# A change to a kernel

A Trainium2 kernel in raw Bass for eight cores. Each change is traced through the code before it is run; then its result is given, and at the end why.

## The inputs

From the reference program:

~~~python
kernel_name = 'mk_seq_preln_d1_jaxref_1024_f5beac'
def setup_inputs(seed: int = 0):
    np.random.seed(seed)
    _w = jnp.asarray
    def _L0_attn_setup():
        import jax, jax.numpy as jnp
        import numpy as np
        HEADS = 16
        key = jax.random.key(seed)
        k0, k1, k2, k3 = jax.random.split(key, 4)
        B, S, E, D = (4, 2048, 1024, 64)
        return {'x': jax.random.normal(k0, (B, S, E), dtype=jnp.float32), 'Wq': jax.random.normal(k1, (E, D), dtype=jnp.float32) * E ** (-0.5), 'Wk': jax.random.normal(k2, (E, D), dtype=jnp.float32) * E ** (-0.5), 'Wv': jax.random.normal(k3, (E, D), dtype=jnp.float32) * E ** (-0.5)}
    _L0_attn_in = _L0_attn_setup()
    def _L0_ffn_setup():
        import jax, jax.numpy as jnp
        import numpy as np
        DIM = 1024
        def _reference_tuple_inner(x, W_r, W_k, W_v, mu_r, mu_k):
            B, T, C = x.shape
            x_prev = jnp.concatenate([jnp.zeros((B, 1, C), x.dtype), x[:, :-1, :]], axis=1)
            xr = mu_r * x + (1.0 - mu_r) * x_prev
            xk = mu_k * x + (1.0 - mu_k) * x_prev
            r = jax.nn.sigmoid(jnp.einsum('btc,dc->btd', xr, W_r))
            k = jnp.einsum('btc,dc->btd', xk, W_k)
            k_act = jnp.square(jax.nn.relu(k))
            out = r * jnp.einsum('btc,dc->btd', k_act, W_v)
            new_state = x[:, -1, :]
            return (out, new_state)
        key = jax.random.key(seed)
        ks = jax.random.split(key, 6)
        B, T, C = (8, 2048, DIM)
        x = jax.random.normal(ks[0], (B, T, C), dtype=jnp.float32)
        s = 1.0 / np.sqrt(C)
        W_r = jax.random.uniform(ks[1], (C, C), jnp.float32, -s, s)
        W_k = jax.random.uniform(ks[2], (C, C), jnp.float32, -s, s)
        W_v = jax.random.uniform(ks[3], (C, C), jnp.float32, -s, s)
        mu_r = jax.random.uniform(ks[4], (C,), jnp.float32)
        mu_k = jax.random.uniform(ks[5], (C,), jnp.float32)
        return {'x': x, 'W_r': W_r, 'W_k': W_k, 'W_v': W_v, 'mu_r': mu_r, 'mu_k': mu_k}
    _L0_ffn_in = _L0_ffn_setup()
    _d = {
        "L0_attn_x": _L0_attn_in["x"],
        "L0_attn_Wq": _L0_attn_in["Wq"],
        "L0_attn_Wk": _L0_attn_in["Wk"],
        "L0_attn_Wv": _L0_attn_in["Wv"],
        "L0_ffn_W_r": _L0_ffn_in["W_r"],
        "L0_ffn_W_k": _L0_ffn_in["W_k"],
        "L0_ffn_W_v": _L0_ffn_in["W_v"],
        "L0_ffn_mu_r": _L0_ffn_in["mu_r"],
        "L0_ffn_mu_k": _L0_ffn_in["mu_k"],
    }
    _x0 = _d["L0_attn_x"]
    _d["L0_attn_x"] = jax.random.normal(jax.random.fold_in(jax.random.key(seed), 1), (4, 4096, 1024), dtype=_x0.dtype)
    del _x0
    return _d
~~~

## The kernel

This version passes the check below. Parts that the changes do not touch are left out, as marked.

~~~python
import numpy as np
from contextlib import ExitStack
import concourse.bass as bass
import concourse.mybir as mybir
from concourse.bass_utils import run_bass_kernel_spmd
F32 = mybir.dt.float32
BF16 = mybir.dt.bfloat16
AF = mybir.ActivationFunctionType
ALU = mybir.AluOpType
AX = mybir.AxisListType
S = 4096
C = 1024
D = 64
CT = 8
KT = 32
TT = 32
TOWN = 16
EPS = 1e-5
RC = 1.0 / C
NPT = 8
NF2 = 20
FBLK = [1, 2, 3, 0]
LN2SEQ = [3] + list(range(4, 16)) + [0, 1, 2]
_PROGRAM_CACHE = {}
def unit_order():
    groups = [[], [], [], [], [], [], [], []]
    for kt in range(4):
        for n in range(4):
            groups[n].append((kt, 512 * n, 512))
    for kt in range(4, 8):
        groups[1].append((kt, 0, 1024))
    for kt in range(8, 12):
        groups[2].append((kt, 0, 1024))
    for kt in range(4, 12):
        groups[3].append((kt, 1024, 1024))
    for kt in range(12, 16):
        for i0 in (0, 1024):
            groups[3].append((kt, i0, 1024))
    for kt in range(16, 20):
        for i0 in (0, 1024):
            groups[4].append((kt, i0, 1024))
    for kt in range(16):
        groups[5].append((kt, 2048, 1024))
    for kt in range(16):
        groups[7].append((kt, 3072, 1024))
    for kt in range(16, 20):
        for i0 in (2048, 3072):
            groups[7].append((kt, i0, 1024))
    for kt in range(20, 32):
        for i0 in (0, 1024, 2048, 3072):
            groups[7].append((kt, i0, 1024))
    return groups
def build_program():
    nc = bass.Bass("TRN2", target_bir_lowering=False)
    x_in = nc.dram_tensor("x_in", [S, C], F32, kind="ExternalInput").ap()
    wqk_in = nc.dram_tensor("wqk_in", [128, 8 * 128], F32, kind="ExternalInput").ap()
    wv_in = nc.dram_tensor("wv_in", [128, 8 * D], F32, kind="ExternalInput").ap()
    wr_in = nc.dram_tensor("wr_in", [128, 8 * C], F32, kind="ExternalInput").ap()
    wk_in = nc.dram_tensor("wk_in", [128, 8 * C], F32, kind="ExternalInput").ap()
    wv2_in = nc.dram_tensor("wv2_in", [128, 8 * C], F32, kind="ExternalInput").ap()
    mu_in = nc.dram_tensor("mu_in", [128, 16], F32, kind="ExternalInput").ap()
    xh_in = nc.dram_tensor("xh_in", [128, 8], F32, kind="ExternalInput").ap()
    hmask_in = nc.dram_tensor("hmask_in", [128, 1], F32, kind="ExternalInput").ap()
    idsw_in = nc.dram_tensor("idsw_in", [128, 256], F32, kind="ExternalInput").ap()
    y_out = nc.dram_tensor("y_out", [2048, C], F32, kind="ExternalOutput").ap()
    groups = unit_order()
    units = [u for g in groups for u in g]
    NU = len(units)
# ... lines 69 to 75 left out
    for n, g in enumerate(groups):
        for u in g:
# ... lines 78 to 87 left out
            ps_after.append(cnt)
    f_of = [u % 2 if u < NF2 else (u - NF2 + 2) % 3 for u in range(NU)]
    f_prev = [max([p for p in range(u) if f_of[p] == f_of[u]], default=-1) for u in range(NU)]
    ctx = ExitStack()
    e = ctx.enter_context
    with ctx:
        idsw = e(nc.sbuf_tensor("idsw", [128, 256], BF16))
        identf = e(nc.sbuf_tensor("identf", [128, 128], F32))
        mu = e(nc.sbuf_tensor("mu", [128, 16], F32))
        hmask = e(nc.sbuf_tensor("hmask", [128, 1], F32))
        xh = e(nc.sbuf_tensor("xh", [128, 8], F32))
        onesf = e(nc.sbuf_tensor("onesf", [128, 128], F32))
        mhalf = e(nc.sbuf_tensor("mhalf", [128, 2], F32))
        dumb = e(nc.sbuf_tensor("dumb", [128, 4], F32))
        bnst = e(nc.sbuf_tensor("bnst", [128, 4, 12], F32))
        ag = e(nc.sbuf_tensor("ag", [128, TT, 2], F32))
        nmean = e(nc.sbuf_tensor("nmean", [128, TT], F32))
        vpe = e(nc.sbuf_tensor("vpe", [128, TT], F32))
        rstd = e(nc.sbuf_tensor("rstd", [128, TT], F32))
        so = e(nc.sbuf_tensor("so", [128, TOWN], F32))
        sp = e(nc.sbuf_tensor("sp", [128, TOWN], F32))
        mo = e(nc.sbuf_tensor("mo", [128, TOWN], F32))
        mean2 = e(nc.sbuf_tensor("mean2", [128, TOWN], F32))
        nmean2 = e(nc.sbuf_tensor("nmean2", [128, TOWN], F32))
        sm2 = e(nc.sbuf_tensor("sm2", [128, TOWN], F32))
        var2 = e(nc.sbuf_tensor("var2", [128, TOWN], F32))
        vpe2 = e(nc.sbuf_tensor("vpe2", [128, TOWN], F32))
        rstd2 = e(nc.sbuf_tensor("rstd2", [128, TOWN], F32))
        nmr2 = e(nc.sbuf_tensor("nmr2", [128, TOWN], F32))
        negm = e(nc.sbuf_tensor("negm", [128, KT], F32))
        ellp = e(nc.sbuf_tensor("ellp", [128, KT * 8], F32))
        ell = e(nc.sbuf_tensor("ell", [128, KT], F32))
        rell = e(nc.sbuf_tensor("rell", [128, KT], F32))
        hx = e(nc.sbuf_tensor("hx", [128, 16], F32))
        hs = e(nc.sbuf_tensor("hs", [128, 8], F32))
        hz = e(nc.sbuf_tensor("hz", [128, 8], F32))
        junkL = e(nc.sbuf_tensor("junkL", [128, 3, 1024 + KT], BF16))
        vs = e(nc.sbuf_tensor("vs", [128, KT * D], BF16))
        def opens(cms):
            return [cm.__enter__() for cm in cms]
        def closes(cms):
            for cm in reversed(cms):
                cm.__exit__(None, None, None)
        wqk_cm = [nc.sbuf_tensor("wqk", [128, 8, 128], BF16),
                  nc.sbuf_tensor("wv", [128, 8, D], BF16)]
        wqk, wv = opens(wqk_cm)
        closes(wqk_cm)
        xf_cm = [nc.sbuf_tensor("xf", [128, TOWN, D], F32)]
        xf, = [e(cm) for cm in xf_cm]
        p0_cm = [nc.sbuf_tensor("P0", [128, 16, 2048], BF16)]
        P0, = opens(p0_cm)
        closes(p0_cm)
        x1_cm = [nc.sbuf_tensor("x1", [128, TOWN, C], F32)]
        x1, = [e(cm) for cm in x1_cm]
        r1a_cm = [nc.sbuf_tensor("xst", [128, 8, C], F32),
                  nc.sbuf_tensor("zst", [128, 8, C], BF16),
                  nc.sbuf_tensor("zT", [128, 2, 8, 1024], BF16)]
        xst, zst, zT = opens(r1a_cm)
        closes(r1a_cm)
        r1b_cm = [nc.sbuf_tensor("wr", [128, 8, C], BF16),
                  nc.sbuf_tensor("wk", [128, 8, C], BF16),
                  nc.sbuf_tensor("wv2", [128, 8, C], BF16),
                  nc.sbuf_tensor("z1T", [128, 8, 1040], BF16),
                  nc.sbuf_tensor("xr", [128, 8, 512], BF16),
                  nc.sbuf_tensor("z1", [128, 2, C], BF16),
                  nc.sbuf_tensor("z1k", [128, C], BF16),
                  nc.sbuf_tensor("fill1", [128, 448], F32)]
        wr, wk, wv2, z1T, xr, z1, z1k, _f1 = [e(cm) for cm in r1b_cm]
        r2a_cm = [nc.sbuf_tensor("qk1", [128, S], BF16),
                  nc.sbuf_tensor("qk2", [128, S], BF16),
                  nc.sbuf_tensor("Prot", [128, 4, 2048], BF16),
                  nc.sbuf_tensor("junk", [128, 3, 1024], BF16),
                  nc.sbuf_tensor("vT", [128, 2, 512], BF16),
                  nc.sbuf_tensor("v_sb", [128, 4, 2, 4, D], BF16)]
        qk1, qk2, Prot, junk, vT, v_sb = opens(r2a_cm)
        closes(r2a_cm)
        r2b_cm = [nc.sbuf_tensor("dxk", [128, 2, 8, 512], BF16),
                  nc.sbuf_tensor("rr", [128, 4, C], BF16),
                  nc.sbuf_tensor("ka", [128, 8, 512], BF16),
                  nc.sbuf_tensor("tmp", [128, C], F32),
                  nc.sbuf_tensor("out_tok", [128, TOWN, D], F32),
                  nc.sbuf_tensor("rl", [128, 2, 1024], BF16)]
        dxk, rr, ka, tmp, out_tok, rl = [e(cm) for cm in r2b_cm]
        outT = tmp
        w8 = tmp[:, 0:512].rearrange("p (a d) -> p a d", d=D)
        F = [e(nc.psum_tensor(f"F{i}", [128, 1024], F32)) for i in range(2)]
        tx_cm = [nc.psum_tensor(f"tx{i}", [128, 8, 128], BF16) for i in range(2)]
        tx = opens(tx_cm)
        closes(tx_cm)
        F.append(e(nc.psum_tensor("F2", [128, 1024], F32)))
        tb_cm = [nc.psum_tensor(f"tb{i}", [128, 8, 128], BF16) for i in range(2)]
        tb = opens(tb_cm)
        closes(tb_cm)
        tf_cm = [nc.psum_tensor(f"tf{i}", [128, 512], F32) for i in range(2)]
        tf = opens(tf_cm)
        closes(tf_cm)
        acc = e(nc.psum_tensor("acc", [128, 1024], F32))
        sem = lambda name: e(nc.semaphore(name))
        D_ID = sem("D_ID")
        D_WQK = sem("D_WQK")
        D_WV = sem("D_WV")
        D_C = sem("D_C")
        D_X = [sem(f"D_X{s}") for s in range(8)]
        D_ZT = [sem(f"D_ZT{s}") for s in range(8)]
        D_R = [sem(f"D_R{t}") for t in range(TOWN)]
        D_WR = sem("D_WR")
        D_WK = sem("D_WK")
        D_WV2 = sem("D_WV2")
        D_T2 = [sem(f"D_T2{i}") for i in range(2)]
        D_Y = sem("D_Y")
        V_C = sem("V_C")
        V_ST = sem("V_ST")
        G_ST = sem("G_ST")
        G_Z = sem("G_Z")
        P_T = sem("P_T")
        A_T = sem("A_T")
        P_QK = sem("P_QK")
        V_QK = sem("V_QK")
        P_SW = sem("P_SW")
        V_SW = sem("V_SW")
        P_V = sem("P_V")
        V_V = sem("V_V")
        P_VT = sem("P_VT")
        V_VT = sem("V_VT")
        P_MX = sem("P_MX")
        V_MX = sem("V_MX")
        P_S = sem("P_S")
        A_EXP = sem("A_EXP")
        V_VS = sem("V_VS")
        P_O = sem("P_O")
        A_OT = sem("A_OT")
        V_OT = sem("V_OT")
        P_OTT = sem("P_OTT")
        A_TOK = sem("A_TOK")
        V_XF = sem("V_XF")
        V_X1 = sem("V_X1")
        V_ST2 = sem("V_ST2")
        R_ST2 = sem("R_ST2")
        V_NM = sem("V_NM")
        A_SD = sem("A_SD")
        A_Z1 = sem("A_Z1")
        P_T2 = sem("P_T2")
        A_T2 = sem("A_T2")
        G_C0 = sem("G_C0")
        V_D = sem("V_D")
        V_XR = sem("V_XR")
        V_XK = sem("V_XK")
        P_R = sem("P_R")
        A_SIG = sem("A_SIG")
        P_K = sem("P_K")
        A_RL = sem("A_RL")
        A_KA = sem("A_KA")
        P_F = sem("P_F")
        V_TMP = sem("V_TMP")
        V_Y = sem("V_Y")
        P_H = sem("P_H")
        V_H = sem("V_H")
        G_H = sem("G_H")
        block = e(nc.Block())
        def own_p(kt):
            return P0[:, kt, :] if kt < 16 else Prot[:, kt % 4, :]
        def vkt(kt):
            return v_sb[:, kt // 8, (kt // 4) % 2, kt % 4, :]
        c_blk = lambda q: 16 + 512 * (FBLK[q] % 2)
        xr_n = lambda q, j: min(j + 1, 3) if q == 0 else 2 * q + 2 + j // 2
        LN2GRP = [(3, 8), (8, 16), (0, 3)]
        ln2_grp = lambda t_: 0 if 3 <= t_ < 8 else 1 if t_ >= 8 else 2
        x1_n = lambda q, j: 2 + 4 * q + j
        NP2 = 5
        t2_n = lambda s: 16 * ((s - NP2) // 2 + 1)
        @block.sync
        def _(sy):
            def load_x(i):
                if i >= 8:
                    sy.wait_ge(G_Z, i - 7)
                sy.dma_start(out=xst[:, i % 8, :],
                             in_=x_in[i * 128:(i + 1) * 128, :]).then_inc(D_X[i % 8], 16)
            for i in range(8):
                load_x(i)
            sy.dma_start(out=identf[:, :], in_=idsw_in[:, 0:128]).then_inc(D_C, 16)
            sy.dma_start(out=mu[:, :], in_=mu_in).then_inc(D_C, 16)
            sy.dma_start(out=hmask[:, :], in_=hmask_in).then_inc(D_C, 16)
            sy.dma_start(out=xh[:, :], in_=xh_in).then_inc(D_C, 16)
            for i in range(TT):
                if i >= NPT:
                    sc = i // 8
                    sy.wait_ge(G_Z, i + 1)
                    if i % 8 == 0 and sc >= 2:
                        sy.wait_ge(P_QK, 2 * (sc - 2) + 2)
                        sy.wait_ge(P_V, 2 * (sc - 2) + 2)
                    sy.dma_start_transpose(
                        out=zT[:, sc % 2, :, (i % 8) * 128:(i % 8 + 1) * 128],
                        in_=zst[:, i % 8, :]).then_inc(D_ZT[i % 8], 16)
                if i + 8 < TT:
                    load_x(i + 8)
            for t_ in range(TOWN):
                sy.wait_ge(P_O, 4 * (t_ + 1))
                sy.dma_start(out=x1[:, t_, :],
                             in_=x_in[t_ * 128:(t_ + 1) * 128, :]).then_inc(D_R[t_], 16)
            for q in range(4):
                if q < 3:
                    for j in range(4):
                        s = x1_n(q + 1, j) - 1
                        t_ = LN2SEQ[s] if s < 16 else 3
                        c0 = 16 + 128 * (t_ % 8)
                        if s < 16:
                            sy.wait_ge(A_Z1, s + 1)
                        else:
                            sy.wait_ge(D_T2[s % 2], t2_n(s - 2))
                        sy.wait_ge(V_XK, q)
                        sy.dma_start_transpose(
                            out=z1T[:, :, c0:c0 + 128],
                            in_=z1[:, s % 2, :] if s < 16 else z1k[:, :]
                            ).then_inc(D_T2[s % 2], 16)
                for j in range(4):
                    t_ = 4 * FBLK[q] + j
                    for h in range(2 if 4 * q + j == 15 else 1):
                        cs = slice(512 * h, 512 * h + 512) if 4 * q + j == 15 else slice(0, C)
                        sy.wait_ge(V_Y, 4 * q + j + 1 + h)
                        sy.dma_start(out=y_out[t_ * 128:(t_ + 1) * 128, cs],
                                     in_=x1[:, t_, cs]).then_inc(D_Y, 16)
            sy.wait_ge(D_Y, 16 * (TOWN + 1))
        @block.gpsimd
        def _(g):
            g.dma_start(out=idsw[:, :], in_=idsw_in).then_inc(D_ID, 16)
            g.wait_ge(D_X[1], 16)
            g.dma_start(out=wqk[:, :, :].rearrange("p a b -> p (a b)"),
                        in_=wqk_in).then_inc(D_WQK, 16)
            g.wait_ge(V_C, 2)
            def scale(a, w, n):
                g.wait_ge(V_ST, 3 * (a + w))
                g.tensor_scalar(nmean[:, a:a + w], ag[:, a:a + w, 0], -1.0, None,
                                ALU.mult).then_inc(G_ST, 1)
                g.tensor_scalar(vpe[:, a:a + w], ag[:, a:a + w, 1], EPS, None,
                                ALU.add).then_inc(G_ST, 1)
                g.wait_ge(G_ST, 3 * n + 2)
                g.tensor_tensor(rstd[:, a:a + w], vpe[:, a:a + w],
                                bass.AP(mhalf, 0, [[2, 128], [0, w]]),
                                ALU.pow).then_inc(G_ST, 1)
                g.wait_ge(G_ST, 3 * n + 3)
            def apply(i):
                if NPT <= i - 8:
                    g.wait_ge(D_ZT[i % 8], 16 * (i // 8 - 1))
                elif i >= 8:
                    g.wait_ge(P_T, i - 7)
                g.tensor_scalar(zst[:, i % 8, :], xst[:, i % 8, :],
                                nmean[:, i:i + 1], rstd[:, i:i + 1],
                                ALU.add, ALU.mult).then_inc(G_Z, 1)
            for h in range(4):
                scale(2 * h, 2, h)
                apply(2 * h)
                apply(2 * h + 1)
                if h == 1:
                    g.dma_start(out=wv[:, :, :].rearrange("p a b -> p (a b)"),
                                in_=wv_in).then_inc(D_WV, 16)
            for n in range(2, 8):
                scale(4 * n, 4, n + 2)
                for i in range(4 * n, 4 * n + 4):
                    apply(i)
            g.wait_ge(G_Z, TT)
            for i in range(TT - 8, TT):
                g.wait_ge(D_ZT[i % 8], 16 * (i // 8))
            g.dma_start(out=wr[:, :, :].rearrange("p a b -> p (a b)"),
                        in_=wr_in).then_inc(D_WR, 16)
            g.dma_start(out=wk[:, :, :].rearrange("p a b -> p (a b)"),
                        in_=wk_in).then_inc(D_WK, 16)
            g.dma_start(out=wv2[:, :, :].rearrange("p a b -> p (a b)"),
                        in_=wv2_in).then_inc(D_WV2, 16)
            for i in (1, 2):
                a, b = LN2GRP[i]
                g.wait_ge(V_ST2, 11 * i + 11)
                g.wait_ge(R_ST2, i)
                g.tensor_tensor(rstd2[:, a:b], vpe2[:, a:b],
                                bass.AP(mhalf, 0, [[2, 128], [0, b - a]]),
                                ALU.pow).then_inc(R_ST2, 1)
            g.wait_ge(A_T2, 5)
            g.wait_ge(V_XK, 1)
            g.tensor_copy(z1T[:, :, 15:16], z1T[:, :, 1039:1040]).then_inc(G_C0, 1)
            g.wait_ge(V_H, 7)
            g.tensor_tensor(hs[:, 4:5], hs[:, 3:4], mhalf[:, 0:1], ALU.pow).then_inc(G_H, 1)
        @block.vector
        def _(v):
            v.memset(mhalf[:, :], -0.5).then_inc(V_C, 1)
            v.memset(onesf[:, :], 1.0).then_inc(V_C, 1)
            v.memset(dumb[:, :], 0.0).then_inc(V_C, 1)
            def stats_a(i):
                v.wait_ge(D_X[i % 8], 16 * (i // 8 + 1))
                v.bn_stats(bnst[:, i % 4, 0:6], xst[:, i % 8, 0:512]).then_inc(V_ST, 1)
            def stats_b(i):
                v.bn_stats(bnst[:, i % 4, 6:12], xst[:, i % 8, 512:1024]).then_inc(V_ST, 1)
                v.wait_ge(V_ST, 3 * i + 2)
                v.bn_aggr(ag[:, i, :], bnst[:, i % 4, :]).then_inc(V_ST, 1)
            def stats(i):
                stats_a(i)
                stats_b(i)
            def qk_evac(n):
                v.wait_ge(P_QK, n + 1)
                v.tensor_copy(qk1[:, n * 512:(n + 1) * 512], tf[0][:, :]).then_inc(V_QK, 1)
            def sw_evac(n):
                v.wait_ge(P_SW, n + 1)
                v.tensor_copy(qk2[:, n * 512:(n + 1) * 512], tf[1][:, :]).then_inc(V_SW, 1)
            def v_evac(sc):
                v.wait_ge(P_V, 2 * sc + 2)
                v.tensor_copy(vT[:, sc % 2, :], tf[1][:, :]).then_inc(V_V, 1)
            def vt_evac(sc):
                v.wait_ge(P_VT, sc + 1)
                v.tensor_copy(v_sb[:, sc, :, :, :],
                              tb[1][:, 0:4, :].rearrange("p m (h d) -> p h m d", d=D)
                              ).then_inc(V_VT, 1)
            def mx(n):
                v.wait_ge(P_MX, n + 1)
                v.reduce_max(negm[:, 4 * n:4 * n + 4],
                             tf[0][:, :].rearrange("p (a b) -> p a b", b=128),
                             axis=AX.X, negate=True).then_inc(V_MX, 1)
            for i in range(9):
                stats(i)
            qk_evac(0)
            stats_a(9)
            sw_evac(0)
            stats_b(9)
            mx(0)
            for i in range(10, 14):
                stats(i)
            qk_evac(1)
            stats_a(14)
            sw_evac(1)
            mx(1)
            stats_b(14)
            stats(15)
            v_evac(0)
            vt_evac(0)
            qk_evac(2)
            stats_a(16)
            sw_evac(2)
            mx(2)
            stats_b(16)
            stats(17)
            qk_evac(3)
            stats_a(18)
            sw_evac(3)
            mx(3)
            stats_b(18)
            stats(19)
            stats(20)
            stats(21)
            v_evac(1)
            stats(22)
            vt_evac(1)
            stats(23)
            qk_evac(4)
            stats_a(24)
            sw_evac(4)
            mx(4)
            stats_b(24)
            stats(25)
            qk_evac(5)
            stats_a(26)
            sw_evac(5)
            mx(5)
            stats_b(26)
            stats(27)
            v_evac(2)
            stats(28)
            vt_evac(2)
            stats(29)
            stats(30)
            stats(31)
            qk_evac(6)
            sw_evac(6)
            mx(6)
            qk_evac(7)
            sw_evac(7)
            mx(7)
            v_evac(3)
            vt_evac(3)
            def x_fold(t_):
                v.wait_ge(D_R[t_], 16)
                v.reduce_sum(xf[:, t_, :], x1[:, t_, :].rearrange("p (j d) -> p d j", d=D),
                             axis=AX.X).then_inc(V_XF, 1)
            for kt in range(KT):
                v.wait_ge(A_EXP, last_unit[kt] + 1)
                v.reduce_sum(ell[:, kt:kt + 1], ellp[:, 8 * kt:8 * kt + pieces[kt]],
# ... lines 470 to 481 left out
            def ln2_x1(s):
                t_ = LN2SEQ[s]
                v.tensor_tensor(
                    x1[:, t_, :], x1[:, t_, :],
                    bass.AP(out_tok, t_ * D, [[TOWN * D, 128], [0, 16], [1, D]]),
                    ALU.add).then_inc(V_X1, 1)
# ... lines 488 to 521 left out
            def ln2_shift(i):
                a, b = LN2GRP[i]
                if i == 0:
                    v.wait_ge(A_SD, 1)
                    v.reciprocal(rstd2[:, a:b], vpe2[:, a:b]).then_inc(R_ST2, 1)
                v.wait_ge(R_ST2, i + 1)
                v.tensor_tensor(nmr2[:, a:b], nmean2[:, a:b], rstd2[:, a:b],
                                ALU.mult).then_inc(V_NM, 1)
            def mix_d(c0, w, o, q, n_d):
                v.tensor_tensor(dxk[:, q % 2, :, o:o + w], z1T[:, :, c0:c0 + w],
                                z1T[:, :, c0 - 1:c0 + w - 1], ALU.subtract).then_inc(V_D, 1)
                v.wait_ge(V_D, n_d)
            def mix_r(c0, w, o, q):
                for ct in range(CT):
                    ins = v.scalar_tensor_tensor(
                        xr[:, ct, o:o + w], dxk[:, q % 2, ct, o:o + w], mu[:, ct:ct + 1],
                        z1T[:, ct, c0 - 1:c0 + w - 1], ALU.mult, ALU.add)
                ins.then_inc(V_XR, 1)
            def mix_k(q):
                c0 = c_blk(q)
                v.wait_ge(V_XR, xr_n(q, 3))
                for ct in range(CT):
                    ins = v.scalar_tensor_tensor(
                        dxk[:, q % 2, ct, :], dxk[:, q % 2, ct, :], mu[:, 8 + ct:9 + ct],
                        z1T[:, ct, c0 - 1:c0 + 511], ALU.mult, ALU.add)
                ins.then_inc(V_XK, 1)
# ... lines 548 to 613 left out
                        mix_d(c0, 256, 256 * h, q + 1, 4 + 2 * q + h)
                        v.wait_ge(P_R, 4 * q + 2 * h + 2)
                        mix_r(c0, 256, 256 * h, q + 1)
                for j in range(4):
                    t_ = 4 * FBLK[q] + j
                    v.wait_ge(P_F, 4 * q + j + 1)
                    v.wait_ge(A_SIG, 4 * q + j + 1)
                    if q or j:
                        v.wait_ge(V_Y, 4 * q + j)
                    if 4 * q + j < 15:
                        v.tensor_tensor(tmp[:, :], F[(8 + j) % 3][:, :], rr[:, j, :],
                                        ALU.mult).then_inc(V_TMP, 1)
                        v.wait_ge(V_TMP, 4 * q + j + 1)
                        v.tensor_tensor(x1[:, t_, :], x1[:, t_, :], tmp[:, :],
                                        ALU.add).then_inc(V_Y, 1)
                    else:
                        for h in range(2):
                            cs = slice(512 * h, 512 * h + 512)
                            v.wait_ge(P_F, 16 + h)
                            v.tensor_tensor(tmp[:, cs], F[(8 + j) % 3][:, cs], rr[:, j, cs],
                                            ALU.mult).then_inc(V_TMP, 1)
                            v.wait_ge(V_TMP, 16 + h)
                            v.tensor_tensor(x1[:, t_, cs], x1[:, t_, cs], tmp[:, cs],
                                            ALU.add).then_inc(V_Y, 1)
                    if q == 0 and j == 0:
                        v.wait_ge(P_H, 2)
                        v.tensor_copy(hs[:, 7:8], tf[0][:, 0:1]).then_inc(V_H, 1)
                        v.wait_ge(V_H, 1)
                        v.tensor_scalar(hx[:, 0:8], xh[:, :], hs[:, 7:8], None,
                                        ALU.add).then_inc(V_H, 1)
                        v.wait_ge(V_H, 2)
                        v.tensor_tensor(hx[:, 8:16], hx[:, 0:8], hx[:, 0:8],
                                        ALU.mult).then_inc(V_H, 1)
        @block.tensor
        def _(t):
            ident = idsw[:, 0:128]
            swap = idsw[:, 128:256]
            def T(i):
                t.wait_ge(G_Z, i + 1)
                if i >= 2:
                    t.wait_ge(A_T, i - 1)
                for ct in range(CT):
                    ins = t.transpose(tx[i % 2][:, ct, :],
                                      zst[:, i % 8, ct * 128:(ct + 1) * 128], ident)
                ins.then_inc(P_T, 1)
            def QK(n):
                if n == 0:
                    t.wait_ge(D_WQK, 16)
                if n < 2:
                    t.wait_ge(A_T, 4 * n + 4)
                else:
                    for i in range(4 * n, 4 * n + 4):
                        t.wait_ge(D_ZT[i % 8], 16 * (i // 8))
                if n >= 1:
                    t.wait_ge(V_MX, n)
                for ct in range(CT):
                    ins = t.matmul(tf[0][:, :], wqk[:, ct, :],
                                   zT[:, (n // 2) % 2, ct, (n % 2) * 512:(n % 2 + 1) * 512],
                                   start=(ct == 0), stop=(ct == CT - 1),
                                   skip_group_check=True)
                ins.then_inc(P_QK, 1)
            def SW(n):
                t.wait_ge(V_QK, n + 1)
                if n % 2:
                    t.wait_ge(V_SW, n)
                elif n:
                    t.wait_ge(V_VT, n // 2)
                t.matmul(tf[1][:, :], swap, qk1[:, n * 512:(n + 1) * 512],
                         start=True, stop=True, skip_group_check=True).then_inc(P_SW, 1)
            def MX(n):
                h = slice(64, 128) if n else slice(0, 64)
                kk, qq = (qk1, qk2) if n else (qk2, qk1)
                if n == 0:
                    t.wait_ge(V_SW, 1)
                for a in range(4):
                    kt = 4 * n + a
                    ins = t.matmul(tf[0][:, a * 128:(a + 1) * 128],
                                   kk[h, kt * 128:(kt + 1) * 128], qq[h, 0:512:4],
                                   start=True, stop=True, skip_group_check=True,
                                   tile_position=(64 if n else 0, 0))
                ins.then_inc(P_MX, 1)
            def VP(sc):
                if sc == 0:
                    t.wait_ge(D_WV, 16)
                t.wait_ge(V_SW, 2 * sc + 2)
                for ct in range(CT):
                    for h in range(2):
                        ins = t.matmul(tf[1][64 * h:64 * h + 64, :], wv[:, ct, :],
                                       zT[:, sc % 2, ct, h * 512:(h + 1) * 512],
                                       start=(ct == 0), stop=(ct == CT - 1),
                                       skip_group_check=True, tile_position=(0, 64 * h))
                        if ct == CT - 1:
                            ins.then_inc(P_V, 1)
            def VT(sc):
                t.wait_ge(V_V, sc + 1)
                for m in range(4):
                    ins = t.transpose(tb[1][:, m, :],
                                      vT[:, sc % 2, m * 128:(m + 1) * 128], ident)
                ins.then_inc(P_VT, 1)
            def fill(u_):
                kt, i0, w = units[u_]
                if u_ in g_first:
                    t.wait_ge(V_SW, g_first[u_] + 1)
                if u_ == NF2:
                    t.wait_ge(A_T, NPT)
                if f_prev[u_] >= 0:
                    t.wait_ge(A_EXP, f_prev[u_] + 1)
                f = F[f_of[u_]]
                t.matmul(f[:, 0:512], qk2[0:64, kt * 128:(kt + 1) * 128],
                         qk1[0:64, i0:i0 + 512], start=True, stop=True,
                         skip_group_check=True, tile_position=(0, 0)).then_inc(P_S, 1)
                if w == 1024:
                    t.matmul(f[:, 512:1024], qk1[64:128, kt * 128:(kt + 1) * 128],
                             qk2[64:128, i0 + 512:i0 + 1024], start=True, stop=True,
                             skip_group_check=True, tile_position=(64, 0)).then_inc(P_S, 1)
            def out_mm(kt):
                t.wait_ge(V_VS, 3 * kt + 3)
                for w in (0, 2, 1, 3):
                    half = w // 2
                    t.matmul(acc[64 * half:64 * half + 64, (w % 2) * 512:(w % 2 + 1) * 512],
                             vs[:, kt * D:(kt + 1) * D],
                             own_p(kt)[:, w * 512:(w + 1) * 512],
                             start=(kt == 0), stop=(kt == KT - 1), skip_group_check=True,
                             tile_position=(0, 64 * half)).then_inc(P_O, 1)
            begun = 0
            def scores(n):
                nonlocal begun
                for _ in range(n):
                    fill(begun)
                    begun += 1
            t.wait_ge(D_ID, 16)
            T(0)
            T(1)
            T(2)
            T(3)
            QK(0)
            T(4)
            T(5)
            SW(0)
            T(6)
            MX(0)
            scores(1)
            T(7)
            scores(1)
            QK(1)
            scores(2)
            SW(1)
            MX(1)
            scores(1)
            VP(0)
            scores(2)
            VT(0)
            scores(3)
            QK(2)
            scores(2)
            SW(2)
            MX(2)
            scores(6)
            QK(3)
            scores(2)
            SW(3)
            MX(3)
            scores(1)
            VP(1)
            scores(3)
            VT(1)
            scores(7)
            QK(4)
            scores(3)
            SW(4)
            MX(4)
            scores(4)
            QK(5)
            scores(3)
            SW(5)
            MX(5)
            scores(1)
            VP(2)
            scores(3)
            VT(2)
            scores(8)
            QK(6)
            scores(3)
            SW(6)
            MX(6)
            scores(3)
            QK(7)
            scores(3)
            SW(7)
            MX(7)
            scores(1)
            VP(3)
            scores(2)
            VT(3)
            nxt = begun
            done = 0
            t.wait_ge(V_MX, 8)
            t.wait_ge(V_VT, 4)
            while nxt < NU:
                fill(nxt)
                if done < KT and last_unit[done] + 4 <= nxt:
                    out_mm(done)
                    done += 1
                nxt += 1
            for kt in range(done, KT):
                out_mm(kt)
            t.wait_ge(A_EXP, NU)
            t.wait_ge(D_C, 64)
            for j in range(8):
# ... lines 823 to 830 left out
            def T2(s):
                if s >= 2:
                    t.wait_ge(A_T2, s - 1)
                t.wait_ge(A_Z1, s + 1)
                for ct in range(CT):
                    src = (z1k[:, ct * 128:(ct + 1) * 128] if s == 0
                           else z1[:, s % 2, ct * 128:(ct + 1) * 128])
                    ins = t.transpose(tb[s % 2][:, ct, :], src, ident)
                ins.then_inc(P_T2, 1)
# ... lines 840 to 915 left out
                                           vs[:, kt * D:(kt + 1) * D],
                                           junkL[:, halo_unit[kt] % 3, 1054 - kt:1055 - kt],
                                           start=(kt == 0), stop=(kt == KT - 1),
                                           skip_group_check=True,
                                           tile_position=(0, 64 * h))
                            if kt == KT - 1:
                                ins.then_inc(P_H, 1)
                V(q, 1)
                V(q, 2)
                V(q, 3)
                if q == 0:
                    t.wait_ge(V_C, 2)
                    t.wait_ge(V_H, 3)
                    t.matmul(tf[1][:, 0:16], onesf[:, :], hx[:, :], start=True, stop=True,
                             skip_group_check=True).then_inc(P_H, 1)
        @block.scalar
        def _(sc):
            sc.wait_ge(V_C, 3)
            sc.activation(dumb[:, 1:2], dumb[:, 0:1], AF.Exp)
            def t_evac(i):
                sc.wait_ge(P_T, i + 1)
                sc.activation(zT[:, i // 8, :, (i % 8) * 128:(i % 8 + 1) * 128],
                              tx[i % 2][:, :, :], AF.Copy).then_inc(A_T, 1)
            def exps(u_):
                kt, i0, w = units[u_]
                if u_ in g_first:
                    sc.wait_ge(V_MX, g_first[u_] + 1)
                if i0 == 0 and kt >= 20:
                    sc.wait_ge(P_O, 4 * (kt - 3))
                if i0 < 2048:
                    dst = own_p(kt)[:, i0:i0 + w]
                elif i0 == 2048:
                    dst = junk[:, u_ % 3, :]
                else:
                    dst = junkL[:, u_ % 3, 31 - kt:31 - kt + 1024]
                sc.wait_ge(P_S, ps_after[u_])
                sc.activation(dst, F[f_of[u_]][:, 0:w], AF.Exp, bias=negm[:, kt:kt + 1],
                              accum_out=ellp[:, ell_col[u_]:ell_col[u_] + 1]
                              ).then_inc(A_EXP, 1)
            for i in range(NPT):
                t_evac(i)
            for u_ in range(NU):
                exps(u_)
            sc.wait_ge(P_O, 4 * KT)
            sc.activation(outT[:, 0:512], acc[:, 0:512], AF.Copy).then_inc(A_OT, 1)
            sc.activation(dumb[:, 2:3], dumb[:, 0:1], AF.Sqrt)
            for h in range(2):
                sc.wait_ge(P_OTT, h + 1)
                sc.activation(
                    out_tok[:, :, :].rearrange("p (h j) d -> p h j d",
                                               h=2)[:, :, 4 * h:4 * h + 4, :],
                    F[0][:, 512 * h:512 * h + 512].rearrange("p (j h d) -> p h j d", h=2, d=D),
                    AF.Copy).then_inc(A_TOK, 1)
            def ln2_apply(s):
                t_ = LN2SEQ[s]
                sc.wait_ge(V_X1, s + 1)
                sc.wait_ge(V_NM, ln2_grp(t_) + 1)
                if 3 <= s < NP2 + 2:
                    sc.wait_ge(P_T2, s - 1)
                elif s >= NP2 + 2:
                    sc.wait_ge(D_T2[s % 2], t2_n(s - 2))
                sc.activation(z1k[:, :] if s == 0 else z1[:, s % 2, :], x1[:, t_, :],
                              AF.Identity,
                              bias=nmr2[:, t_:t_ + 1],
                              scale=rstd2[:, t_:t_ + 1]).then_inc(A_Z1, 1)
            def t2_evac(s):
                c0 = 16 + 128 * (LN2SEQ[s] % 8)
                sc.wait_ge(P_T2, s + 1)
                if s == 0:
                    sc.activation(z1T[:, :, 527:528], tb[0][:, :, 127:128],
                                  AF.Copy).then_inc(A_T2, 1)
                else:
                    sc.activation(z1T[:, :, c0:c0 + 128], tb[s % 2][:, :, :],
                                  AF.Copy).then_inc(A_T2, 1)
            def sig(q, j):
                sc.wait_ge(P_R, 4 * q + j + 1)
                if q >= 1:
                    sc.wait_ge(V_TMP, 4 * (q - 1) + j + 1)
                f = F[j % 3] if j < 3 else F[1]
                sc.activation(rr[:, j, :], f[:, :], AF.Sigmoid).then_inc(A_SIG, 1)
            def relu_sq(q, k_):
                sc.wait_ge(P_K, 4 * q + k_ + 1)
                sc.activation(rl[:, k_ % 2, :], F[k_ % 3][:, :], AF.Relu).then_inc(A_RL, 1)
                if q >= 1 and k_ == 0:
                    sc.wait_ge(P_F, 4 * q)
                sc.wait_ge(A_RL, 4 * q + k_ + 1)
                sc.activation(ka[:, 2 * k_:2 * k_ + 2, :].rearrange("p a b -> p (a b)"),
                              rl[:, k_ % 2, :], AF.Square).then_inc(A_KA, 1)
# ... lines 1004 to 1049 left out
    def rows(w):
        n = w.shape[1]
        return np.ascontiguousarray(w.reshape(8, 128, n).transpose(1, 0, 2).reshape(128, 8 * n))
# ... lines 1053 to 1084 left out
~~~

## The check

Each version is built for the chip and then run in the instruction-level simulator with its race detector on. The run must end, and the outputs must be finite and agree with the reference within bounds. A version can fail by a data race, a semaphore race, a deadlock, NaN or inf, wrong values, a read of memory that it has not written, or a refusal by the build. The simulator fills memory that was never written with NaN and refuses most reads of bytes that still belong to an earlier tile.

## Change 1, to the kernel above

~~~diff
--- before.py
+++ after.py
@@ -17,7 +17,8 @@
 TOWN = 16
 EPS = 1e-5
 RC = 1.0 / C
-NPT = 8
+NPT = 16
+NA = 8
 NF2 = 20
 FBLK = [1, 2, 3, 0]
 LN2SEQ = [3] + list(range(4, 16)) + [0, 1, 2]
@@ -201,6 +202,7 @@
         G_Z = sem("G_Z")
         P_T = sem("P_T")
         A_T = sem("A_T")
+        V_T = sem("V_T")
         P_QK = sem("P_QK")
         V_QK = sem("V_QK")
         P_SW = sem("P_SW")
@@ -246,6 +248,7 @@
         block = e(nc.Block())
         def own_p(kt):
             return P0[:, kt, :] if kt < 16 else Prot[:, kt % 4, :]
+        zt_n = lambda i: 16 * ((i - NPT) // 8 + 1)
         def vkt(kt):
             return v_sb[:, kt // 8, (kt // 4) % 2, kt % 4, :]
         c_blk = lambda q: 16 + 512 * (FBLK[q] % 2)
@@ -327,26 +330,26 @@
                 g.wait_ge(G_ST, 3 * n + 3)
             def apply(i):
                 if NPT <= i - 8:
-                    g.wait_ge(D_ZT[i % 8], 16 * (i // 8 - 1))
+                    g.wait_ge(D_ZT[i % 8], zt_n(i - 8))
                 elif i >= 8:
                     g.wait_ge(P_T, i - 7)
                 g.tensor_scalar(zst[:, i % 8, :], xst[:, i % 8, :],
                                 nmean[:, i:i + 1], rstd[:, i:i + 1],
                                 ALU.add, ALU.mult).then_inc(G_Z, 1)
-            for h in range(4):
+            for h in range(8):
                 scale(2 * h, 2, h)
                 apply(2 * h)
                 apply(2 * h + 1)
                 if h == 1:
                     g.dma_start(out=wv[:, :, :].rearrange("p a b -> p (a b)"),
                                 in_=wv_in).then_inc(D_WV, 16)
-            for n in range(2, 8):
-                scale(4 * n, 4, n + 2)
+            for n in range(4, 8):
+                scale(4 * n, 4, n + 4)
                 for i in range(4 * n, 4 * n + 4):
                     apply(i)
             g.wait_ge(G_Z, TT)
             for i in range(TT - 8, TT):
-                g.wait_ge(D_ZT[i % 8], 16 * (i // 8))
+                g.wait_ge(D_ZT[i % 8], zt_n(i))
             g.dma_start(out=wr[:, :, :].rearrange("p a b -> p (a b)"),
                         in_=wr_in).then_inc(D_WR, 16)
             g.dma_start(out=wk[:, :, :].rearrange("p a b -> p (a b)"),
@@ -380,6 +383,10 @@
             def stats(i):
                 stats_a(i)
                 stats_b(i)
+            def t_evac(i):
+                v.wait_ge(P_T, i + 1)
+                v.tensor_copy(zT[:, i // 8, :, (i % 8) * 128:(i % 8 + 1) * 128],
+                              tx[i % 2][:, :, :]).then_inc(V_T, 1)
             def qk_evac(n):
                 v.wait_ge(P_QK, n + 1)
                 v.tensor_copy(qk1[:, n * 512:(n + 1) * 512], tf[0][:, :]).then_inc(V_QK, 1)
@@ -406,28 +413,38 @@
             sw_evac(0)
             stats_b(9)
             mx(0)
-            for i in range(10, 14):
-                stats(i)
+            stats(10)
+            stats(11)
+            stats(12)
+            t_evac(8)
+            stats(13)
             qk_evac(1)
-            stats_a(14)
+            t_evac(9)
+            t_evac(10)
             sw_evac(1)
             mx(1)
-            stats_b(14)
+            t_evac(11)
+            stats(14)
+            v_evac(0)
             stats(15)
-            v_evac(0)
-            vt_evac(0)
             qk_evac(2)
             stats_a(16)
+            vt_evac(0)
+            mx(2)
             sw_evac(2)
-            mx(2)
             stats_b(16)
-            stats(17)
+            t_evac(12)
+            stats_a(17)
+            t_evac(13)
+            stats_b(17)
+            t_evac(14)
+            t_evac(15)
+            stats(18)
             qk_evac(3)
-            stats_a(18)
+            stats_a(19)
             sw_evac(3)
             mx(3)
-            stats_b(18)
-            stats(19)
+            stats_b(19)
             stats(20)
             stats(21)
             v_evac(1)
@@ -650,7 +667,9 @@
             swap = idsw[:, 128:256]
             def T(i):
                 t.wait_ge(G_Z, i + 1)
-                if i >= 2:
+                if i - 2 >= NA:
+                    t.wait_ge(V_T, i - 1 - NA)
+                elif i >= 2:
                     t.wait_ge(A_T, i - 1)
                 for ct in range(CT):
                     ins = t.transpose(tx[i % 2][:, ct, :],
@@ -661,9 +680,11 @@
                     t.wait_ge(D_WQK, 16)
                 if n < 2:
                     t.wait_ge(A_T, 4 * n + 4)
+                elif n < 4:
+                    t.wait_ge(V_T, 4 * n + 4 - NA)
                 else:
                     for i in range(4 * n, 4 * n + 4):
-                        t.wait_ge(D_ZT[i % 8], 16 * (i // 8))
+                        t.wait_ge(D_ZT[i % 8], zt_n(i))
                 if n >= 1:
                     t.wait_ge(V_MX, n)
                 for ct in range(CT):
@@ -683,6 +704,7 @@
             def MX(n):
                 h = slice(64, 128) if n else slice(0, 64)
                 kk, qq = (qk1, qk2) if n else (qk2, qk1)
+                t.wait_ge(V_QK, n + 1)
                 if n == 0:
                     t.wait_ge(V_SW, 1)
                 for a in range(4):
@@ -715,7 +737,7 @@
                 if u_ in g_first:
                     t.wait_ge(V_SW, g_first[u_] + 1)
                 if u_ == NF2:
-                    t.wait_ge(A_T, NPT)
+                    t.wait_ge(V_T, NPT - NA)
                 if f_prev[u_] >= 0:
                     t.wait_ge(A_EXP, f_prev[u_] + 1)
                 f = F[f_of[u_]]
@@ -754,30 +776,41 @@
             MX(0)
             scores(1)
             T(7)
+            scores(2)
+            T(8)
+            QK(1)
             scores(1)
-            QK(1)
-            scores(2)
+            T(9)
+            T(10)
             SW(1)
             MX(1)
+            T(11)
             scores(1)
             VP(0)
+            QK(2)
+            scores(1)
+            VT(0)
+            scores(1)
+            MX(2)
+            SW(2)
             scores(2)
-            VT(0)
-            scores(3)
-            QK(2)
+            T(12)
+            scores(1)
+            T(13)
+            scores(1)
+            T(14)
+            scores(1)
+            T(15)
             scores(2)
-            SW(2)
-            MX(2)
-            scores(6)
             QK(3)
             scores(2)
             SW(3)
             MX(3)
-            scores(1)
+            scores(2)
             VP(1)
             scores(3)
             VT(1)
-            scores(7)
+            scores(8)
             QK(4)
             scores(3)
             SW(4)
@@ -952,9 +985,11 @@
                 sc.activation(dst, F[f_of[u_]][:, 0:w], AF.Exp, bias=negm[:, kt:kt + 1],
                               accum_out=ellp[:, ell_col[u_]:ell_col[u_] + 1]
                               ).then_inc(A_EXP, 1)
-            for i in range(NPT):
+            for i in range(NA - 1):
                 t_evac(i)
-            for u_ in range(NU):
+            exps(0)
+            t_evac(NA - 1)
+            for u_ in range(1, NU):
                 exps(u_)
             sc.wait_ge(P_O, 4 * KT)
             sc.activation(outT[:, 0:512], acc[:, 0:512], AF.Copy).then_inc(A_OT, 1)
~~~

### Trace

1. The diff, in order.
   - Constants: `NPT` 8 to 16, new `NA = 8`.
   - New semaphore `V_T`; new lambda `zt_n`, giving `D_ZT` targets.
   - GpSimd: `apply` and the final drain use `zt_n`; eight two-wide `scale` calls, then n = 4..7 with index `n + 4`.
   - Vector: new `t_evac` (tx to zT), and a new order for stats 10..19, `vt_evac(0)`, `mx(2)`, `sw_evac(2)`.
   - Tensor: `T`, `QK` and the `NF2` wait use `V_T`; `MX` gains a `V_QK` wait; `T(8)`..`T(15)` are interleaved, `MX(2)` goes before `SW(2)`, `VT(0)` after `QK(2)`, and score counts change.
   - Scalar: `exps(0)` runs before `t_evac(7)`.

2. Names, legality, space. `NA` is module level; `V_T` and `zt_n` are in `build_program`, visible to the engine functions. The scalar `t_evac` is a separate local name. The new copy reads bf16 [128, 8, 128] from PSUM and writes bf16 to SBUF, which the Trainium skill allows VectorE at element-aligned addresses. For i = 8..15, `i // 8` is 1, inside zT's two slots. One more semaphore stays below the 256 on the core, of which some are reserved. No buffer grows.

3. DMA counts. Sync transposes only i >= 16, so each `D_ZT[s]` gets two increments of 16. `zt_n(16..23)` = 16 and `zt_n(24..31)` = 32. `QK(4)` waits 16 on slots 0..3 and `QK(7)` 32 on slots 4..7; the drain waits 32. Could transpose 24 meet a wait meant for transpose 16? It waits `G_Z` 25, and `apply(24)` has itself waited `D_ZT[0] >= 16`, so the first increment has landed in full.

4. GpSimd indices. `scale` gets n = 0..7 and then 8..11; its waits 3n+2 and 3n+3 match three `G_ST` increments per call. `scale(14, 2, 7)` waits `V_ST` 48, after stats 15; `scale(16, 4, 8)` waits 60, after stats 19. The vector list keeps stats in order 0..31, each a before its b, so the 3i+2 waits are exact.

5. zst reuse. `apply(8)` waits `P_T` 1, `apply(16)` waits 9, `apply(23)` waits 16: each is the transpose that read the slot's old tile. `apply(24)` waits for the DMA of tile 16. The last weight loads over zst follow `G_Z` 32 and all eight DMA waits, and the T reads precede through those applies.

6. zT reuse. Slot 1 is first written by vector `t_evac(8..15)`. `QK(2)` waits `V_T` 4 and `QK(3)` waits 8, exactly tiles 8..11 and 12..15. `VP(1)` follows `QK(3)` on the same queue. Transpose 16 enters slot 0 after `P_QK` 2 and `P_V` 2; transpose 24 enters slot 1 after `P_QK` 4 and `P_V` 4. PE waited for `A_T` 8 and `V_T` 8 before those increments, so writes over the evacuations are ordered too.

7. tx banks. F0 and F1 hold banks 0..3, tx0/tx1 banks 4/5 (also F2), and tb/tf/acc banks 6/7. `T(8)` waits `A_T` 7 and `T(9)` `A_T` 8, the scalar readers of the same buffers. `T(10)` takes the new branch (8 >= 8) with `V_T` 1, that is `t_evac(8)`; `T(15)` waits `V_T` 6, `t_evac(13)`. Does F2 collide with the last tx reads? Unit 20 is the first with `f_of` 2, and `t.wait_ge(V_T, NPT - NA)` asks for 8. Units 18, 19, 20 come after `VP(1)`, and no T follows. Units below 20 touch F0 and F1 only.

8. Banks 6 and 7 under the new order. `QK(2)` writes tf[0] after `V_MX` 2. `MX(2)` now precedes `SW(2)`, which used to supply the `V_QK` wait; `t.wait_ge(V_QK, n + 1)` asks for 3, covering both qk1 tiles 8..11 and the bank. Its qk2 operand covers columns 0:512 only, from `sw_evac(0)`. `QK(3)` waits `V_MX` 3. On tf[1]: `VP(0)` waits `V_SW` 2, `VT(0)` `V_V` 1, `SW(2)` `V_VT` 1, `SW(3)` `V_SW` 3, `VP(1)` `V_SW` 4. Each waits for the previous reader.

9. Deadlock, early part. Scalar reaches `exps(0)` after `t_evac(6)`; it needs `V_MX` 1 and unit 0. PE issues T6, MX0 and unit 0 before T7, and vector reaches `mx(0)` after stats 9, whose load needs `G_Z` 2. Then `t_evac(7)` frees `QK(1)`. Unit 2 needs `A_EXP` 1. `T(8)` needs `G_Z` 9, hence stats 9; vector's `t_evac(8)` comes after stats 12, whose load needs `G_Z` 5.

10. Middle part. Vector goes `qk_evac(1)`, t_evac 9, 10, `sw_evac(1)`, `mx(1)`, t_evac 11; PE goes QK1, unit 3, T9, T10, SW1, MX1, T11, unit 4. T9..T11 need `G_Z` 12 at most, from stats 11. Unit 4 needs `V_SW` 2 and `A_EXP` 3. Then VP0, QK2, unit 5, VT0, unit 6 (`A_EXP` 5, with `mx(1)` already passed), MX2, SW2 face `v_evac(0)`, stats 15, `qk_evac(2)`, `vt_evac(0)`, `mx(2)`, `sw_evac(2)`. The orders agree. stats_a(16)'s load needs only `G_Z` 9.

11. Tiles 12..15. T12 needs `G_Z` 13 and `V_T` 3; T14 and T15 need `scale(14)`, after stats 15. Vector serves t_evac 12, 13, 14, 15 around stats 17, whose load needs `G_Z` 10. `QK(3)` follows units 12 and 13; unit 12 needs `V_SW` 3, already evacuated. Sync blocks at i = 16 on `G_Z` 17, which needs stats 19; loads through 23 were queued earlier, so it is reached.

12. Later counts. Scores before `QK(4)` sum to 29 instead of 31. Thereafter unit 40 follows SW4, unit 48 follows SW5, and 63 are begun after `VP(3)`'s two. Group 7 starts at unit 64, so the drain loop first calls `out_mm(0)` at 68 and `out_mm(16)` at 85, before unit 88 whose exp waits `P_O` 68. This rhythm is independent of 63 versus 65.

13. The printed groups place units 4, 12, 20, 40, 48 and 64 as group starts; the omitted `g_first` and `ps_after` code is outside the change. Left-out later phases hold no changed line.

14. Weighing. No race, cycle or illegal operand was found. The riskiest new access is unit 20 writing F2 over the tx banks, closed by the `V_T` 8 wait; next is `MX(2)` ahead of `SW(2)`, closed by the added `V_QK` wait. The values computed stay those of the same dataflow. The forecast is a pass.

Verdict before the run: it passes the check (chance of passing: 91 in 100).

### Result

The version passed the check. It also gave the right result on a Trainium2 chip.

## Why change 1 passed

A near version read memory that it had not written, or went out of bounds:

~~~text
RuntimeError: Attempt to read data for sbuf tensor qk1 (id: 54) accessed memory that's uninitialized
~~~

From that version to this one:

~~~diff
--- before.py
+++ after.py
@@ -705,4 +705,5 @@
                 h = slice(64, 128) if n else slice(0, 64)
                 kk, qq = (qk1, qk2) if n else (qk2, qk1)
+                t.wait_ge(V_QK, n + 1)
                 if n == 0:
                     t.wait_ge(V_SW, 1)
~~~

The change moves `MX(2)` ahead of `SW(2)`. `MX(2)` takes `kk[h, kt * 128:(kt + 1) * 128]` with `kk` = qk1 and kt = 8..11, columns 1024 to 1535, which only `qk_evac(2)` writes. In the passing kernel `SW(2)` stood before `MX(2)` on the tensor queue, and its `t.wait_ge(V_QK, n + 1)` protected the read. In the new order the earlier waits reach only `V_QK` 2, from `SW(1)`. `VT(0)` waits for `v_evac(0)`, which the vector queue issues before `stats(15)` and `qk_evac(2)`, so it gives no cover.

The near version differs by one line, `t.wait_ge(V_QK, n + 1)` in `MX`. Without it the simulator stopped on uninitialized qk1. The message names neither reader nor columns; by the code the reader is `MX(2)`, the only `MX` now without a preceding `SW` of its own index, so the only one for which the added wait is not already met. By the code, the line also keeps `MX(2)` from overwriting tf[0] while `qk_evac(2)` reads it; the Trainium skill's PSUM page makes such same-bank access a collision. That second hazard was not run separately. The deciding rule comes from the code: a semaphore wait must order a read after its writer on another engine, and here the added wait does so.

F2 over the tx banks is likewise held by `t.wait_ge(V_T, NPT - NA)`, 8, at unit 20.

The trace in hindsight. The forecast was right. Step 8 decided it: it saw that `SW(2)` "used to supply the `V_QK` wait" and that the added wait asks for 3, covering both the qk1 columns and the tf[0] bank. The near version's message confirms the first half. The recount agrees: 18 units begun before `VP(1)`, 29 before `QK(4)`, 63 after `VP(3)`, `out_mm(16)` at 85. Step 13 leaves `g_first` and `ps_after` to lines left out, and step 12 uses `last_unit`, whose definition is also left out. The passing run settles the deadlock doubts of steps 9 to 11 for the simulated run.

To carry over. When an instruction is moved ahead of another on the same queue, list the waits the other one supplied and check that each one that the moved instruction's reads and PSUM writes need is still made before them.
